# A change to a kernel

A Trainium2 kernel in raw Bass. Each change is traced through the code before it is run; then its result is given, and at the end why.

## The inputs

From the reference program:

~~~python
kernel_name = 'mk_macaron_d4_jaxref_r8_9af52e'
~~~

The reference program's inputs, by name, type and shape:

~~~text
L0_attn_x: float32 [2, 512, 256]
L0_attn_W_xy: float32 [512, 256]
L0_attn_ig_w: float32 [16, 16, 16]
L0_attn_ig_b: float32 [16, 16]
L0_attn_ag_w: float32 [16, 16, 16]
L0_attn_ag_b: float32 [16, 16]
L0_attn_a_param: float32 [256]
L0_attn_conv_w: float32 [4, 256]
L0_attn_conv_b: float32 [256]
L0_attn_W_resid: float32 [256, 256]
L0_ffn_w_gate: float32 [1024, 256]
L0_ffn_w_up: float32 [1024, 256]
L0_ffn_w_down: float32 [256, 1024]
L1_attn_ln_w: float32 [256]
L1_attn_ln_b: float32 [256]
L1_attn_W_in: float32 [256, 768]
L1_attn_b_in: float32 [768]
L1_attn_W_out: float32 [256, 256]
L1_attn_b_out: float32 [256]
L1_ffn_gate_w: float32 [8, 256]
L1_ffn_W: float32 [256, 256]
L1_ffn_atoms: float32 [64, 2048]
L1_ffn_expert_atom_weights: float32 [8, 64]
L1_ffn_importance: float32 [8, 2048]
L1_ffn_mask_idx: int32 [2048]
L2_attn_Wq: float32 [256, 256]
L2_attn_bq: float32 [256]
L2_attn_Wk: float32 [256, 256]
L2_attn_bk: float32 [256]
L2_attn_Wv: float32 [256, 256]
L2_attn_bv: float32 [256]
L2_attn_Wo: float32 [256, 256]
L2_attn_bo: float32 [256]
L2_ffn_Wr: float32 [8, 256]
L2_ffn_Wg: float32 [8, 176, 256]
L2_ffn_Wu: float32 [8, 176, 256]
L2_ffn_Wd: float32 [8, 256, 176]
L2_ffn_Wsg: float32 [352, 256]
L2_ffn_Wsu: float32 [352, 256]
L2_ffn_Wsd: float32 [256, 352]
L3_attn_W_Q: float32 [16, 128, 256]
L3_attn_W_K: float32 [16, 128, 256]
L3_attn_W_V: float32 [16, 128, 256]
L3_attn_W_O: float32 [16, 256, 128]
L3_ffn_weight: float32 [256, 256]
L3_ffn_bias: float32 [256]
~~~

## The kernel

This version passes the check below. Parts that the changes do not touch are left out, as marked.

~~~python
from contextlib import ExitStack
import numpy as np
import concourse.bass as bass
from concourse import mybir
ALU = mybir.AluOpType
ACT = mybir.ActivationFunctionType
AX_X = mybir.AxisListType.X
F32 = mybir.dt.float32
F32R = mybir.dt.float32r
BF16 = mybir.dt.bfloat16
I32 = mybir.dt.int32
U32 = mybir.dt.uint32
# ... lines 13 to 16 left out
TT = T // P
# ... lines 18 to 80 left out
def build(nc, a, out, stop=N_UNITS):
    with ExitStack() as ctx:
# ... lines 83 to 85 left out
        def sem(name):
            if name in REUSED:
                name = REUSED[name][0]
            if name not in sems:
                sems[name] = ctx.enter_context(nc.semaphore(name))
            return sems[name]
# ... lines 92 to 118 left out
        drh = sb("drh", [P, E * 2 * D + 2 * D], F32R)
        with ExitStack() as alias:
            wo_raw = alias.enter_context(nc.sbuf_tensor("wo_raw", [P, H * D], F32))
        drl = sb("drl", [P, E * 2 * D + 2 * D], F32R)
# ... lines 123 to 132 left out
        def f32(ap):
            return ap.bitcast(F32)
# ... lines 135 to 230 left out
        def units_done(eng, k):
            if (k + 1) // 2:
                eng.wait_ge(sem("x_res0"), 4 * ((k + 1) // 2))
# ... lines 234 to 243 left out
        def dr(at, n):
            return drh[:, at:at + n], drl[:, at:at + n]
        LN_AT = {u: u for u in range(N_UNITS)} | {20: 19, 19: 20}
        def dve_stats(v, u, tiles=range(TT)):
            if u >= stop:
                return
            b = u % 2
            if u < 2:
                v.wait_ge(sem(f"x_in{b}"), 16)
            else:
                v.wait_ge(sem(f"x_res{b}"), 4 * (u // 2))
            for i in tiles:
                v.bn_stats(stats[:, b, i, :], x[:, TT * b + i, :]).then_inc(sem("ln_stats"), 1)
            k = LN_AT[u]
            if tiles[-1] < TT - 1:
                return
            for i in range(TT):
                v.wait_ge(sem("ln_stats"), TT * k + i + 1)
                v.bn_aggr(mv[:, b, i, :], stats[:, b, i, :]).then_inc(sem("ln_aggr"), 1)
            v.wait_ge(sem("ln_aggr"), TT * (k + 1))
            if u in NORM_ACT:
                v.tensor_scalar(negm[:, b, :], mv[:, b, :, 0], -1.0, None, ALU.mult).then_inc(sem("ln_negm"), 1)
            v.tensor_scalar(veps[:, b, :], mv[:, b, :, 1], EPS, None, ALU.add).then_inc(sem("ln_veps"), 1)
# ... lines 267 to 277 left out
        def dve_norm(v, u, tiles=range(TT)):
            if u >= stop:
                return
            b = u % 2
            if u in NORM_ACT and not (KIND[u] == LIN1 and tiles[-1] == TT - 1):
                return
            if u not in NORM_ACT:
                v.wait_ge(sem("ln_rstd"), LN_AT[u] + 1)
                if u >= 2:
                    v.wait_ge(sem("ln_T"), 2 * (LN_AT[u - 2] + 1))
                for i in tiles:
                    v.tensor_scalar(xn[:, b, i, :], x[:, TT * b + i, :], mv[:, b, i, 0:1], rstd[:, b, i:i + 1],
                                    ALU.subtract, ALU.mult).then_inc(sem("ln_xn"), 1)
            if KIND[u] == LIN1 and tiles[-1] == TT - 1:
                for i in range(TT):
                    v.wait_ge(sem("ln_xn"), TT * u + i + 1)
                    v.bn_stats(l_st[:, 6 * i:6 * i + 6], xn[:, b, i, :]).then_inc(sem("l_stats"), 1)
                for i in range(TT):
                    v.wait_ge(sem("l_stats"), TT * b + i + 1)
                    v.bn_aggr(l_mv[:, 2 * i:2 * i + 2], l_st[:, 6 * i:6 * i + 6]).then_inc(sem("l_aggr"), 1)
# ... lines 298 to 305 left out
        def dve_ln(v, u):
            dve_stats(v, u)
            dve_norm(v, u)
# ... lines 309 to 362 left out
        def pe_warm(pe, n, bank):
            pe.wait_ge(sem("const_ob"), 1)
            for _ in range(n):
                pe.matmul(ps[:, bank, :], onesb[:, :], onesb[:, :].rearrange("p (o n) -> p o n", o=1).to_broadcast([P, TT, P]),
                          start=True, stop=True, skip_group_check=True)
# ... lines 368 to 436 left out
        def pool_resident(g, name, done_unit=None, pieces=None):
            cols, k = RES[name]
            n, at = cols // k, RES_AT[name]
            dh, dlo = {"wt": (drh, drl), "sh2": (whf, wlf)}.get(name, (rch, rcl))
# ... lines 441 to 514 left out
        def ffn_loop(eng, u, step, first, last):
            n = CHUNKS[KIND[u]]
            first()
# ... lines 518 to 525 left out
        def pe_ffn(pe, u):
# ... lines 527 to 536 left out
            def down(j, p, first=False, final=False):
                pe.wait_ge(sem("ffn_lo"), f0 + 1 + j)
                pe.wait_ge(sem("w_split"), r0 + 1 + j)
                if first:
                    units_done(pe, u)
                for t in range(TT):
                    last = mm3(pe, acc(t), (ffn_hh[:, p, t * P:(t + 1) * P], ffn_hl[:, p, t * P:(t + 1) * P]),
                               w(p, W_DOWN, D), first and t % 2 == 0, final)
# ... lines 545 to 547 left out
            def first():
# ... lines 549 to 553 left out
                down(0, 0, first=True)
# ... lines 555 to 566 left out
            ffn_loop(pe, u, step, first, last)
        def act_ffn(s, u):
# ... lines 569 to 580 left out
            def first():
# ... lines 582 to 588 left out
            ffn_loop(s, u, step, first, last)
        def dve_ffn(v, u):
# ... lines 591 to 604 left out
            def first():
                step(0, 0)
                step(1, 1)
                dve_stats(v, u + 1)
            def last(n):
                dve_norm(v, u + 1)
# ... lines 611 to 614 left out
            ffn_loop(v, u, step, first, last)
# ... lines 616 to 858 left out
        def dve_combine(v, u, part):
            b, m = u % 2, MOE2_AT[u] // 2
            late = u == 17
            for k in range(2):
                a_ = 2 * part + k
                v.wait_ge(sem(f"m_got{a_ % 4}"), 16 * (2 * (2 * m + b) + (1 if late else a_ // 4) + 1))
                if k:
                    v.wait_ge(*since("m_comb", 2 * TT * (2 * m + b) + a_))
                xt = x[:, TT * b + part, :]
                ins = v.scalar_tensor_tensor(out=xt, in0=m_late[:, a_, :] if late else m_gath[:, a_ % 4, :], scalar=m_w[:, b, part, k:k + 1], in1=xt,
                                             op0=ALU.mult, op1=ALU.add)
                ins.then_inc(sem("m_comb"), 1)
                if k:
                    v.wait_ge(*since("m_comb", 2 * TT * (2 * m + b) + a_ + 1))
                    v.sem_inc(sem(f"x_res{b}"), 1)
        def dve_moe2(v, u):
# ... lines 875 to 952 left out
                then(v.tensor_reduce(m_rs, m_ex, AX_X, ALU.add))
                settled()
                then(v.reciprocal(m_ri, m_rs))
                settled()
                then(v.scalar_tensor_tensor(out=m_w, in0=m_ex[:, :, :, 0:2], scalar=0.5,
                                            in1=m_ri.rearrange("p b (i o) -> p b i o", o=1).to_broadcast([P, NB, TT, 2]),
                                            op0=ALU.mult, op1=ALU.mult))
            def x_lo(n):
                v.wait_ge(*since("t_xhi", n + 1))
                if n >= 2:
                    v.wait_ge(*since("t_gu", n - 1))
                v.tensor_tensor(xt_full(xl, n), ps[:, 2 + n % 2, 0:D], f32(xt_full(xh, n)), ALU.subtract)\
                    .then_inc(sem("t_xlo"), 1)
            def h(n):
                v.wait_ge(*since("t_s", n + 1))
                if n >= 2:
                    v.wait_ge(*since("t_hT", n - 1))
                v.tensor_tensor(m_h[:, n % 2, 0:P], m_ts[:, n % 2, 0:P], ps[:, 4 + n % 2, FE:FE + P], ALU.mult)
                def twice(t):
                    return t.rearrange("p (o n) -> p o n", o=1).to_broadcast([P, 2, FE - P])
                v.tensor_tensor(m_h[:, n % 2, P:2 * P].rearrange("p (o n) -> p o n", o=2)[:, :, 0:FE - P],
                                twice(m_ts[:, n % 2, P:FE]), twice(ps[:, 4 + n % 2, FE + P:2 * FE]), ALU.mult)\
                    .then_inc(sem("t_h"), 1)
            def h_lo(n):
                v.wait_ge(*since("t_hhi", n + 1))
                if n >= 2:
                    v.wait_ge(*since("t_down", n - 1))
                v.tensor_tensor(m_hTl[:, n % 2, 0:P], ps[:, 6 + n % 2, 0:P], f32(m_hTh[:, n % 2, 0:P]), ALU.subtract)
                low = m_hTh[HF:P, n % 2, P:2 * P]
                v.tensor_tensor(low, ps[HF:P, 6 + n % 2, P:2 * P], f32(low), ALU.subtract).then_inc(sem("t_hlo"), 1)
            dve_stats(v, u + 1)
            top(0)
            v.memset(m_h[:, :, FE:D], 0.0).then_inc(sem("m_hpad"), 1)
            chunk_h(0, 0)
            index(0)
            chunk_lo(0, 0)
            dve_norm(v, u + 1)
            chunk_h(0, 1)
            chunk_lo(0, 1)
            place(0)
            chunk_h(0, 2)
            chunk_lo(0, 2)
            dve_T(v, u + 1)
            table(0)
            residual(0)
            top(1)
            chunk_h(1, 0)
            index(1)
            chunk_lo(1, 0)
            place(1)
            chunk_h(1, 1)
            chunk_lo(1, 1)
            table(1)
            chunk_h(1, 2)
            chunk_lo(1, 2)
            for n in range(n0 - 1, n0 + N2 + 1):
                if n + 1 < n0 + N2:
                    x_lo(n + 1)
                if n == n0 - 1:
                    residual(1)
                if n == n0 + 4:
                    weights()
                if n0 <= n < n0 + N2:
                    h(n)
                if n == n0 + N2 - 1:
# ... lines 1018 to 1033 stand in the diff
            g.wait_ge(sem("ln_xn"), TT * (u + 1))
            g.wait_ge(sem("m_xzero"), 16 * 8)
            for i in range(TT):
                for k in range(2):
                    c = 2 * i + k
                    g.indirect_dma_start(out=xs[b][:, :],
                                         out_offset=bass.IndirectOffsetOnAxis(ap=m_pos[:, b, c:c + 1], axis=0),
                                         in_=xn[:, b, i, :], in_offset=None).then_inc(sem(f"m_scat{b}"), 16)
        def pool_gather_y(g, u, half):
            b, q = u % 2, MOE2_AT[u]
            if half == 0:
                for p in range(2):
                    last = N2 * (q // 2) + NT * (b + 1)
                    g.wait_ge(*since(f"m_out{p}", 16 * ((last + 1 - p) // 2)))
                if b == 0:
                    g.wait_ge(*since("sh_lo", SH_CH * 2 * (q // 2 + 1)))
            for c in range(TT * half, TT * half + TT):
                if u < 17 and 2 * TT * q + c >= 4:
                    g.wait_ge(*since("m_comb", 2 * TT * q + c - 3))
                g.indirect_dma_start(out=m_late[:, c, :] if u == 17 else m_gath[:, c % 4, :], out_offset=None, in_=ys[b][:, :],
                                     in_offset=bass.IndirectOffsetOnAxis(ap=m_pos[:, b, c:c + 1], axis=0))\
                    .then_inc(sem(f"m_got{c % 4}"), 16)
        def pool_moe2(g, u):
            m = MOE2_AT[u] // 2
# ... lines 1058 to 1063 stand in the diff
            pool_gather_y(g, u, 1)
            pool_ln(g, u + 2)
        def pool_wo3(g):
            for k in range(4):
                at = slice(k * SLOT, (k + 1) * SLOT)
                g.wait_ge(*since("wo_raw", 16 * 4))
                g.tensor_scalar(drh[:, at], wo_raw[:, at], 1.0, 1.0, ALU.mult, ALU.mult).then_inc(sem("wo_hi"), 1)
                g.wait_ge(*since("wo_hi", k + 1))
                g.tensor_tensor(drl[:, at], wo_raw[:, at], f32(drh[:, at]), ALU.subtract).then_inc(sem("wo_lo"), 1)
        def sp_wo3(sp):
            units_done(sp, 16)
            for k in range(4):
                sp.dma_start(wo_raw[:, k * SLOT:(k + 1) * SLOT], a["wo3"][:, k * SLOT:(k + 1) * SLOT])\
                    .then_inc(sem("wo_raw"), 16)
        def sp_moe2(sp, u):
            m = MOE2_AT[u] // 2
            n0 = N2 * m
            def load(n):
                j, b = n % NT, (n - n0) // NT
                if j == 0:
                    sp.wait_ge(*since(f"m_scat{b}", 16 * 2 * TT * (m + 1)))
                    sp.wait_ge(*since("r2_logits", 2 * (m + 1)))
                if n >= 4:
                    sp.wait_ge(*since("t_x", n - 3))
                sp.dma_start(m_xs[:, n % 4, :], xs[b][j * P:(j + 1) * P, :]).then_inc(sem(f"m_in{n % 4}"), 16)
            def store(n):
                j, b = n % NT, (n - n0) // NT
                sp.wait_ge(*since("t_y", n + 1))
                sp.dma_start(ys[b][j * P:(j + 1) * P, :], m_y[:, n % 2, :]).then_inc(sem(f"m_out{n % 2}"), 16)
            for n in range(n0, n0 + 4):
                load(n)
            for n in range(n0, n0 + N2 + 3):
                if n + 4 < n0 + N2:
                    load(n + 4)
                if n - 3 >= n0:
                    store(n - 3)
                if m == 1 and n == n0 + N2:
                    sp.wait_ge(*since("t_x", n0 + N2))
                    sp.wait_ge(sem("x_res0"), 4 * 9)
                    sp.wait_ge(*since("sh_lo", SH_CH * 2 * NB))
                    for p in range(2):
                        sp_chunks(sp, 20, 0, p)
        FFN_UNITS = [u for u in range(N_UNITS) if KIND[u] == FFN0]
        RG_IG, RG_AG, RG_WR = 1024, 1280, 1536
        def pe_rglru(pe, u):
            if u % 2:
                return
            pe.wait_ge(sem("w_split"), RAW0["rglru"] + 2)
            def project(b):
                for m in range(4):
                    mm3c(pe, ps[:, RG_BANKS[b][m], :], [rc(c * 512 + m * P, P) for c in range(DC)],
                         [xT(b, c) for c in range(DC)]).then_inc(sem("rg_xy"), 1)
            def gates(b, c):
                pe.wait_ge(sem("rg_clo"), DC * b + c + 1)
                mm3(pe, ps[:, RG_BANKS[b][c], :], rc(RG_IG + c * P, P), (rg_ch[b][:, c, :], rg_cl[b][:, c, :]), True, True)\
                    .then_inc(sem("rg_gates"), 1)
                pe.wait_ge(sem("rg_gelu"), DC * b + c + 1)
                mm3(pe, ps[:, RG_BANKS[b][DC + c], :], rc(RG_AG + c * P, P), (rg_ch[b][:, c, :], rg_cl[b][:, c, :]),
                    True, True).then_inc(sem("rg_gates"), 1)
            def out(b):
                pe.wait_ge(sem("rg_glo"), DC * (b + 1))
                units_done(pe, u + b)
                for t in range(TT):
                    last = mm3c(pe, acc(t), [(rg_ch[b][:, c, t * P:(t + 1) * P], rg_cl[b][:, c, t * P:(t + 1) * P])
                                             for c in range(DC)], [rc(RG_WR + c * D, D) for c in range(DC)])
                    if t % 2:
# ... lines 1130 to 1141 left out
            pe_warm(pe, 6, 2)
            for name, count, n in (("rg_n", 3, 6), ("rg_m2", 1, 8), ("rg_m2", 2, 8), ("rg_m2", 4, 6), ("rg_in", 2, 8),
                                   ("rg_scan", 2, 6)):
                pe.wait_ge(sem(name), count)
                pe_warm(pe, n, 2)
            out(0)
            for name, count, n in (("rg_in", 4, 4), ("rg_scan", 4, 5)):
                pe.wait_ge(sem(name), count)
                pe_warm(pe, n, 2)
            out(1)
            pe.wait_ge(sem("x_res0"), 8)
            pe_warm(pe, 8, 2)
# ... lines 1154 to 1217 left out
        def dve_rglru(v, u):
# ... lines 1219 to 1267 left out
            dve_stats(v, u + 1)
            conv(0, 0)
            dve_norm(v, u + 1)
# ... lines 1271 to 1291 left out
            dve_stats(v, u + 2)
            dve_norm(v, u + 2)
            dve_residual(v, u + 1, 1.0, [("rg_out", 3), ("rg_out", 4)])
            dve_T(v, u + 2)
        def pe_moe1(pe, u):
# ... lines 1297 to 1302 left out
            def pair(k):
                for t in range(TT):
                    if not isinstance(k, int) or k > 0:
                        pe.wait_ge(sem("moe_acc"), 2 * TT * pairs * m - 2 * TT + 2 * t + 2 + k * 2 * TT)
                    for c in range(DC):
                        at = (c * E + k * 2) * D
                        r = drh[:, bass.ds(at, 2 * D)], drl[:, bass.ds(at, 2 * D)]
                        last = mm3(pe, ps[:, 2 + t, :], xTt(b, c, t), r, c == 0, c == DC - 1)
                    last.then_inc(sem("moe_mm"), 1)
                    if isinstance(k, int) and k == 0 and t == 0:
                        pe_logits_T(pe, u)
            pair(0)
            with pe.Fori(1, pairs) as k:
                pair(k)
            pe.wait_ge(sem("rt_step"), R_OPS * ROUTED.index(u) + 1)
            pe_T(pe, u + 1)
            units_done(pe, u)
            for t in range(TT):
                last = mm3c(pe, acc(t), [xTt(b, c, t) for c in range(DC)],
                            [dr(RES_AT["wt"] + c * D, D) for c in range(DC)])
                if t % 2:
                    last.then_inc(sem("moe_w"), 1)
        def act_moe1(s, u):
            act_router(s, u)
            if u in (10, 11):
                for e in range(4 * (u - 10), 4 * (u - 10) + 4):
                    act_expert_hi(s, 0, e)
            act_norm(s, u + 1)
            act_T(s, u + 1)
        def dve_moe1(v, u):
            b, m = u % 2, MOE_AT[u]
            pairs = E // 2
            dve_router(v, u, 0)
            stats_at = 0 if KIND[min(u + 1, N_UNITS - 1)] == LIN1 else 1
            for k in range(pairs):
                for t in range(TT):
                    v.wait_ge(sem("moe_mm"), TT * pairs * m + TT * k + t + 1)
                    for e in range(2):
                        n = 2 * TT * pairs * m + 2 * (TT * k + t) + e
                        if positive(n):
                            v.wait_ge(sem("moe_acc"), n)
                        xt = x[:, TT * b + t, :]
                        v.scalar_tensor_tensor(out=xt, in0=ps[:, 2 + t, e * D:(e + 1) * D],
                                               scalar=w_moe1[:, t, 2 * k + e:2 * k + e + 1], in1=xt,
                                               op0=ALU.mult, op1=ALU.add).then_inc(sem("moe_acc"), 1)
                    if k == stats_at:
                        dve_stats(v, u + 1, (t,))
                    if k == stats_at + 1:
                        dve_norm(v, u + 1, (t,))
                if k == 2 and KIND[min(u + 1, N_UNITS - 1)] == LIN1:
                    dve_norm2(v, u + 1)
            dve_T(v, u + 1)
            dve_residual(v, u, 0.5, [("moe_w", 2 * m + 1), ("moe_w", 2 * m + 2)])
        def pe_scale3(pe, u):
            b = u % 2
            pe_ready(pe, u)
            pe.wait_ge(sem("q3_ready"), 2)
            if u == 18:
                pe.wait_ge(*since("t_hlo", 2 * N2))
            for t in range(TT):
                n = 0
                for c in range(DC):
                    for half in xTt(b, c, t):
                        last = pe.matmul(acc(t), half, qt[:, c, :], start=(n == 0), stop=(n == 3))
                        n += 1
                if t % 2:
# ... lines 1369 to 1379 stand in the diff
                for p in range(2):
                    n, r = chunk_cols(20, p), RAW0[20] + p
                    s.wait_ge(sem(f"w_raw{p}"), 16 * (RAW0[20] // 2) + 16)
                    s.activation(wh[:, p, 0:n], raw[:, p, 0:n], ACT.Copy).then_inc(sem("w_hi"), 1)
                act_norm(s, 20)
                act_T(s, 20)
            if u == 22:
                act_T(s, 23)
        def dve_bias3(v, u):
            v.wait_ge(sem("const_in"), 16 * CONSTS)
            for t in range(TT):
                xt = x[:, TT * (u % 2) + t, :]
                v.scalar_tensor_tensor(out=xt, in0=bias3[:, :], scalar=0.5, in1=xt, op0=ALU.mult, op1=ALU.add)\
                    .then_inc(sem("f3_bias"), 1)
        def dve_residual3(v, u):
            m = F3_AT[u]
            v.wait_ge(*since("f3_bias", 4 * (m + 1)))
            dve_residual(v, u, 0.5, [("f3_out", 2 * m + 1), ("f3_out", 2 * m + 2)])
        def dve_ffn3(v, u):
            if u == 18:
                dve_bias3(v, 18)
                dve_residual3(v, 18)
                dve_stats(v, 20)
                for p in range(2):
                    n = chunk_cols(20, p)
                    v.wait_ge(sem("w_hi"), RAW0[20] + p + 1)
                    v.tensor_tensor(wl[:, p, 0:n], raw[:, p, 0:n], f32(wh[:, p, 0:n]), ALU.subtract)\
                        .then_inc(sem("w_split"), 1)
                dve_T(v, 20)
            if u >= 22:
                dve_stats(v, u + 1)
                dve_bias3(v, u)
                dve_norm(v, u + 1)
                dve_residual3(v, u)
                dve_T(v, u + 1)
        F3_AT = {u: n for n, u in enumerate(v for v in range(N_UNITS) if KIND[v] == FFN3)}
        L_Q, L_WO = 1024, 1792
        def pool_rsqrt(g, dst, src, n, name):
            g.tensor_tensor(dst, src, nhalf[:, 0:n], ALU.pow).then_inc(sem(name), 1)
        def pe_lin1(pe, u):
            b = u % 2
            pe.wait_ge(sem("w_split"), RAW0["lin1"] + 4)
            pe_ready(pe, u)
            for t in range(TT):
                mm3c(pe, ps[:, 2 + t, :], [xTt(b, c, t) for c in range(DC)], [rc(c * 2 * D, 2 * D) for c in range(DC)])\
                    .then_inc(sem("l_kvmm"), 1)
            for k in range(3):
                if k == 0:
                    units_done(pe, u)
                    pe_warm(pe, 9, 7)
                    pe.wait_ge(sem("l_kv"), TT * b + 3)
                mm3c(pe, ps[:, 2 + k, :], [rc(L_Q + (c * 3 + k) * P, P) for c in range(DC)],
                     [xT(b, c) for c in range(DC)]).then_inc(sem("l_qmm"), 1)
            pe_warm(pe, 5, 7)
            units_done(pe, u)
            pe.wait_ge(sem("l_prod"), TT * (b + 1))
            for c in range(DC):
                for t in range(TT):
                    last = pe.matmul(ps[:, 6, c:c + 1], lin_xn[:, b, t, c * P:(c + 1) * P], ones[:, 0:1],
                                     start=(t == 0), stop=(t == TT - 1))
            last.then_inc(sem("l_sum"), 1)
            pe_T(pe, u + 1)
            pe_warm(pe, 6, 7)
            pe.wait_ge(sem("l_qlo"), DC * (b + 1))
            for t in range(TT):
# ... lines 1445 to 1508 left out
            v.scalar_tensor_tensor(out=lin_qa[:, :], in0=ps[:, 2, :], scalar=lin_cols[:, 4:5], in1=lin_feat[:, 0, :],
                                   op0=ALU.add, op1=ALU.mult).then_inc(sem("l_qf"), 1)
            v.wait_ge(sem("l_qmm"), 3 * b + 2)
            v.scalar_tensor_tensor(out=lin_qb[:, :], in0=ps[:, 3, :], scalar=lin_cols[:, 5:6], in1=lin_feat[:, 1, :],
                                   op0=ALU.add, op1=ALU.mult).then_inc(sem("l_qb"), 1)
            v.wait_ge(sem("l_qf"), 4 * b + 1)
            v.wait_ge(sem("l_qb"), b + 1)
            v.tensor_tensor(lin_qa[:, :], lin_qa[:, :], lin_qb[:, :], ALU.add).then_inc(sem("l_qf"), 1)
            v.wait_ge(sem("l_sum"), b + 1)
            v.tensor_copy(lin_a, ps[:, 6, 0:DC]).then_inc(sem("l_a"), 1)
            v.wait_ge(sem("l_a"), b + 1)
            v.wait_ge(sem("l_qf"), 4 * b + 2)
            v.tensor_scalar(lin_qf[:, 0, :], lin_qa[:, :], lin_a[:, 0:1], None, ALU.mult).then_inc(sem("l_qf"), 1)
            v.wait_ge(sem("l_qmm"), 3 * b + 3)
            v.tensor_scalar(lin_qf[:, 1, :], ps[:, 4, :], lin_cols[:, 6:7], lin_a[:, 1:2], ALU.add, ALU.mult)\
                .then_inc(sem("l_qf"), 1)
            for c in range(DC):
                v.wait_ge(sem("l_qhi"), DC * b + c + 1)
                v.tensor_tensor(lin_ql[:, c, :], lin_qf[:, c, :], f32(lin_qh[:, c, :]), ALU.subtract)\
                    .then_inc(sem("l_qlo"), 1)
            dve_T(v, u + 1)
            v.wait_ge(sem("l_xb"), TT * (b + 1))
            dve_residual(v, u, 1.0, [("l_out", 2 * b + 1), ("l_out", 2 * b + 2)])
        A2_HEADS = {14: 0, 15: H}
        A3_HEADS = {20: 2 * H, 21: 3 * H}
        A2_FILL = {14: 0, 15: 4 + 3 * H}
        A3_FILL = {20: 2 * (4 + 3 * H), 21: 2 * (4 + 3 * H) + 7 * H}
        def pe_scores(pe, n, q, k):
            for i in range(TT):
                if positive(n * TT - TT + max(i, 1) + 1):
                    pe.wait_ge(sem("at_nmx"), n * TT - TT + max(i, 1) + 1)
                bank, at = S_AT[i]
                o = ps[:, bank, at:at + KEYS[i]]
                if isinstance(q(i), tuple):
                    last = mm3(pe, o, q(i), k(KEYS[i]), True, True)
                else:
                    last = pe.matmul(o, q(i), k(KEYS[i]), start=True, stop=True, skip_group_check=True)
                last.then_inc(sem("at_s"), 1)
        def dve_min(v, n, par, p, groups=((0, 1), (2,), (3,))):
            for tiles in groups:
                v.wait_ge(sem("at_s"), tiles[-1] + 1 + n * TT)
                if not isinstance(n, int):
                    v.sem_inc(sem("dve_turn"), 1)
                for i in tiles:
                    bank, at = S_AT[i]
                    v.tensor_tensor_reduce(p[:, par, P_AT[i]:P_AT[i + 1]], ps[:, bank, at:at + KEYS[i]],
                                           maskrow[:, T - KEYS[i]:T], 1.0, -NEG, ALU.add, ALU.min,
                                           h_nmx[:, par, i:i + 1]).then_inc(sem("at_nmx"), 1)
        def act_exp(s, n, par, scale, p, tiles=range(TT)):
            for i in tiles:
                s.wait_ge(sem("at_nmx"), max(i, 1) + 1 + n * TT)
                s.activation(p[:, par, P_AT[i]:P_AT[i + 1]], p[:, par, P_AT[i]:P_AT[i + 1]], ACT.Exp,
                             bias=h_nmx[:, par, i:i + 1], scale=scale, accum_out=h_sum[:, par, i:i + 1])\
                    .then_inc(sem("at_exp"), 1)
        def dve_rinv(v, n, par, parts=(0, 1)):
            for part in parts:
                sl = slice(0, TT - 1) if part == 0 else slice(TT - 1, TT)
                v.wait_ge(sem("at_exp"), TT - 1 + part + n * TT)
                v.reciprocal(h_inv[:, par, sl], h_sum[:, par, sl]).then_inc(sem("at_rinv"), 1)
        def pool_norm(g, n, par, p):
            for i in range(TT):
                if i in (0, TT - 1):
                    g.wait_ge(sem("at_rinv"), (1 if i == 0 else 2) + n * 2)
                    if not isinstance(n, int):
                        g.sem_inc(sem("pool_turn"), 1)
                pp = p[:, par, P_AT[i]:P_AT[i + 1]]
# ... lines 1575 to 1583 stand in the diff
                        at = PT_AT[kb] - PT_AT[blocks[0]] + (i - kb) * P
                        last = pe.transpose(ps[:, banks[f], at:at + P], p[:, par, P_AT[i] + kb * P:P_AT[i] + (kb + 1) * P],
                                            ident[:, :])
                last.then_inc(sem("at_fill"), 1)
        def pe_pv(pe, o, fill, v, pth, ptl, start, stop):
            for kb in range(TT):
                if kb < len(FILLS):
                    pe.wait_ge(sem("at_flo"), fill + kb + 1)
                r = slice(PT_AT[kb], PT_AT[kb + 1])
                last = mm3(pe, o[:, kb * P:T], v(kb), (pth[:, r], ptl[:, r]), start and kb == 0, stop and kb == TT - 1)
            return last
        def act_fill(s, fill, bank, dst, cols=T, **how):
            s.wait_ge(sem("at_fill"), fill + 1)
            func = ACT.Identity if how else ACT.Copy
            s.activation(dst, ps[:, bank, 0:cols], func, **how).then_inc(sem("at_fhi"), 1)
        def dve_fill(v, fill, bank, dst, hi, cols=T, bias=None, scale=None):
            v.wait_ge(sem("at_fhi"), fill + 1)
            if scale is not None:
                ins = v.scalar_tensor_tensor(out=dst, in0=ps[:, bank, 0:cols], scalar=scale, in1=f32(hi),
                                             op0=ALU.mult, op1=ALU.subtract)
            elif bias is None:
                ins = v.tensor_tensor(dst, ps[:, bank, 0:cols], f32(hi), ALU.subtract)
            else:
                ins = v.scalar_tensor_tensor(out=dst, in0=ps[:, bank, 0:cols], scalar=bias, in1=f32(hi),
                                             op0=ALU.add, op1=ALU.subtract)
            ins.then_inc(sem("at_flo"), 1)
        def pt_cols(f):
            return PT_AT[FILLS[f][0]], PT_AT[FILLS[f][-1] + 1]
        def a2_v(kb, j):
            lo = slice(j * P, j * P + P)
            return drh[:, kb * 8 * VS:(kb + 1) * 8 * VS][:, lo], drl[:, kb * 8 * VS:(kb + 1) * 8 * VS][:, lo]
        def a2_vslot(hi, kb):
            return (drh if hi else drl)[:, kb * 8 * VS:(kb + 1) * 8 * VS].rearrange("p (h n) -> p h n", h=8)[:, :, 0:HD2]
        def pe_att2(pe, u):
            b, n0, f0 = u % 2, A2_HEADS[u], A2_FILL[u]
            pe.wait_ge(sem("w_split"), RAW0["att2"] + 4)
            pe_ready(pe, u)
            for f in range(4):
                if f == 3:
                    pe_fill_start(pe, f0 + 1)
                at = (f % 2) * 512 + (f // 2) * P
                mm3c(pe, ps[:, f % 3, :], [rc(at + c * D, P) for c in range(DC)], [xT(b, c) for c in range(DC)])\
                    .then_inc(sem("at_fill"), 1)
            if u == 14:
                pe.wait_ge(*since("t_hlo", N2))
            else:
                units_done(pe, u)
            for t in range(TT):
                last = mm3c(pe, acc(t), [xTt(b, c, t) for c in range(DC)], [rc(1024 + c * D, D) for c in range(DC)])
                if t % 2:
                    last.then_inc(sem("a2_v"), 1)
            def scores(h):
                if h == 1:
                    pe.wait_ge(sem("a2_second"), 16 * 6 * (b + 1))
                else:
                    pe.wait_ge(sem(f"a2_stack{h % 2}"), 16 * 6 * ((n0 + h) // 2 + 1 - (h % 2) * (b + 1)))
                pe_scores(pe, n0 + h,
                          lambda i: a2_sq[0:3 * HD2, h % 2, i * P:(i + 1) * P], lambda n: a2_sk[0:3 * HD2, h % 2, 0:n])
            pe_warm(pe, 5, 3)
            scores(0)
            def context(h):
                if h % 8 == 0:
                    pe.wait_ge(sem("a2_vlo"), TT * (2 * b + h // 8 + 1))
                pe_pv(pe, ps[:, 6 + h // 8, :], f0 + 4 + 3 * h, lambda kb: a2_v(kb, h % 8), a2_pth, a2_ptl,
                      h % 8 == 0, h % 8 == 7).then_inc(sem("a2_pv"), 1)
            for h in range(H):
# ... lines 1650 to 1654 left out
                else:
                    pe_warm(pe, 9, 0)
                pe_transpose_p(pe, n0 + h, h % 2, a2_p, [0, 1, 2], [f - 2, f - 1, f] if h else [f0 + 4, f0 + 2, f0 + 3])
# ... lines 1658 to 1665 left out
        def act_att2(s, u):
# ... lines 1667 to 1671 left out
            s.wait_ge(sem("a2_vzero"), 6)
# ... lines 1673 to 1700 left out
        def dve_att2(v, u):
# ... lines 1702 to 1716 left out
            v.wait_ge(sem("a2_vzero"), 6)
# ... lines 1718 to 1722 left out
            for h in range(H):
                if u == 14 and h in (1, 2, 5, 6):
                    dve_combine(v, 13, (1, 2, 5, 6).index(h))
                if 7 <= h < 7 + TT:
                    dve_stats(v, u + 1, (h - 7,))
                if 12 <= h < 12 + TT:
                    dve_norm(v, u + 1, (h - 12,))
# ... lines 1730 to 1790 left out
            for dst, parts in ((a2_sq, (a2_qh, a2_qh, a2_ql)), (a2_sk, (a2_kh, a2_kl, a2_kh))):
                for k, src in enumerate(parts):
                    eng.dma_start(f32(dst[k * HD2:(k + 1) * HD2, h % 2, :]), f32(src[rows, h // 8, :]))\
                        .then_inc(sem(signal), 16)
        V_FILLS, BODY = 2, 14
        SIDE = {20: 19}
        def pair_fills(last):
            names = [("v", 0, 0), ("v", 0, 1)]
            for hh in range(2):
                if not (last and hh == 1):
                    names += [("q", hh, 0), ("k", hh, 0)]
                names += [("p", hh, f) for f in range(3)] + [("z", hh, 0)]
            banks = [1, 2, 0, 1, 2, 0, 1, 2] + ([0, 1, 0, 2] if last else [0, 1, 0, 1, 2, 0])
            seen = {2: -2, 0: -1, 1: -3}
            out_ = {}
            for place, (name, bank) in enumerate(zip(names, banks)):
                out_[name] = (place, bank, seen[bank])
                seen[bank] = place
            return out_
        def pe_att3(pe, u):
            b, n0, f0, r0 = u % 2, A3_HEADS[u], A3_FILL[u], RAW0[u]
            side = SIDE.get(u)
            def fill(base, place, bank, earlier):
                pe_fill_start(pe, base + earlier + 1)
            def qk(hh, banks, starts):
                for k in range(2):
                    pe_fill_start(pe, starts[k])
                    at = k * 2 * D + hh * P
                    mm3c(pe, ps[:, banks[k], :], [w(0, at + c * 2 * P) for c in range(DC)],
                         [xT(b, c) for c in range(DC)]).then_inc(sem("at_fill"), 1)
            def scores(n, fill_done):
                pe.wait_ge(sem("at_flo"), fill_done)
                pe_scores(pe, n, lambda i: (a3_qh[:, i * P:(i + 1) * P], a3_ql[:, i * P:(i + 1) * P]),
                          lambda k: (a3_kh[:, 0:k], a3_kl[:, 0:k]))
            def out_head(h, done, start=False, final=False):
                pe.wait_ge(sem("at_flo"), done)
                r = drh[:, bass.ds(h * D, D)], drl[:, bass.ds(h * D, D)]
                for t in range(TT):
                    last = mm3(pe, acc(t), (a3_zh[:, t * P:(t + 1) * P], a3_zl[:, t * P:(t + 1) * P]), r,
                               start and t % 2 == 0, final)
                    if final and t % 2:
                        last.then_inc(sem("a3_out"), 1)
            def pair(r, first=False, last=False):
                fills = pair_fills(last)
                base = f0 + 2 + r * BODY
                n = r * 2 + n0
                at = {k: base + v[0] for k, v in fills.items()}
                starts = {k: base + v[2] + 1 for k, v in fills.items()}
                bank = {k: v[1] for k, v in fills.items()}
                pe.wait_ge(sem("w_split"), r0 + 2 + r * 2)
                for f in range(2):
                    pe_fill_start(pe, starts["v", 0, f])
                    for t in (2 * f, 2 * f + 1):
                        m = mm3c(pe, ps[:, bank["v", 0, f], (t % 2) * D:(t % 2 + 1) * D], [xTt(b, c, t) for c in range(DC)],
                                 [w(1, c * 2 * P, 2 * P) for c in range(DC)])
                    m.then_inc(sem("at_fill"), 1)
                for hh in range(2):
                    done = last and hh == 1
                    if not done:
                        if hh == 1:
                            pe.wait_ge(sem("w_split"), r0 + 3 + r * 2)
                        qk(1 - hh, [bank["q", hh, 0], bank["k", hh, 0]], [starts["q", hh, 0], starts["k", hh, 0]])
                    if side and first and hh == 1:
                        pe_T(pe, side)
                    if first and hh == 0 and not side:
                        units_done(pe, u)
# ... lines 1857 to 1863 stand in the diff
                        scores(n + (hh + 1), at["k", hh, 0] + 1)
                    if side and first and hh == 1:
                        units_done(pe, u)
                        out_head(0, at["z", 0, 0] + 1, start=True)
                    pe_fill_start(pe, starts["z", hh, 0])
                    pe_pv(pe, ps[:, bank["z", hh, 0], :], at["p", hh, 0],
                          lambda kb: (a3_vh[:, kb, hh * P:(hh + 1) * P], a3_vl[:, kb, hh * P:(hh + 1) * P]),
                          a3_pth, a3_ptl, True, True).then_inc(sem("at_fill"), 1)
                return at
            pe_ready(pe, u)
            pe.wait_ge(sem("w_split"), r0 + 1)
            pe.wait_ge(*since("wo_lo", 4))
            qk(0, [2, 0], [f0 - 1, f0])
            scores(n0, f0 + 2)
            pair(0, first=True)
            with pe.Fori(1, H // 2 - 1) as r:
                pair(r)
            at = pair(H // 2 - 1, last=True)
            pe.wait_ge(sem("at_flo"), f0 + 7 * H - 1)
            pe_T(pe, u + 1)
            out_head(H - 1, at["z", 1, 0] + 1, final=True)
        def act_att3(s, u):
            b, n0, f0 = u % 2, A3_HEADS[u], A3_FILL[u]
            def pair(r, last=False, first=False):
                fills = pair_fills(last)
                base, n = f0 + 2 + r * BODY, r * 2 + n0
                def one(key, dst, cols=T, **how):
                    act_fill(s, base + fills[key][0], fills[key][1], dst, cols, **how)
                for f in range(2):
                    one(("v", 0, f), a3_vh[:, 2 * f:2 * f + 2, :].rearrange("p t n -> p (t n)"))
                for hh in range(2):
                    done = last and hh == 1
                    if not done:
                        one(("q", hh, 0), a3_qh[:, :], scale=-SCALE3)
                        one(("k", hh, 0), a3_kh[:, :])
                    if u in SIDE and first and hh == 1:
                        act_T(s, SIDE[u])
                    for f in range(3):
                        lo, hi = pt_cols(f)
                        one(("p", hh, f), a3_pth[:, lo:hi], hi - lo)
                    if not done:
                        act_exp(s, n + (hh + 1), 1 - hh, -1.0, a3_p)
                    one(("z", hh, 0), a3_zh[:, :])
                    if u in SIDE and first and hh == 0:
                        act_norm(s, SIDE[u])
            act_fill(s, f0, 2, a3_qh[:, :], scale=-SCALE3)
            act_fill(s, f0 + 1, 0, a3_kh[:, :])
            act_exp(s, n0, 0, -1.0, a3_p)
            pair(0, first=True)
            with s.Fori(1, H // 2 - 1) as r:
                pair(r)
            pair(H // 2 - 1, last=True)
            act_T(s, u + 1)
        def dve_att3(v, u):
            b, n0, f0 = u % 2, A3_HEADS[u], A3_FILL[u]
            side = SIDE.get(u)
            def pair(r, last=False, first=False):
                fills = pair_fills(last)
                base, n = f0 + 2 + r * BODY, r * 2 + n0
                def one(key, dst, src, cols=T, scale=None):
                    dve_fill(v, base + fills[key][0], fills[key][1], dst, src, cols, scale=scale)
                for f in range(2):
                    one(("v", 0, f), a3_vl[:, 2 * f:2 * f + 2, :].rearrange("p t n -> p (t n)"),
                        a3_vh[:, 2 * f:2 * f + 2, :].rearrange("p t n -> p (t n)"))
                for hh in range(2):
                    done = last and hh == 1
                    if side and first and hh == 0:
                        dve_combine(v, 17, 2)
                    if not done:
                        one(("q", hh, 0), a3_ql[:, :], a3_qh[:, :], scale=-SCALE3)
                    if side and first and hh == 0:
                        dve_combine(v, 17, 3)
                    if not done:
                        one(("k", hh, 0), a3_kl[:, :], a3_kh[:, :])
                    if side and first and hh == 1:
                        dve_bias3(v, side)
                        dve_T(v, side)
# ... lines 1941 to 1943 left out
                    if side and first and hh == 1:
                        dve_residual3(v, side)
                    if not done:
                        dve_min(v, n + (hh + 1), 1 - hh, a3_p)
                        if side and first and hh == 0:
                            dve_stats(v, side)
                        dve_rinv(v, n + (hh + 1), 1 - hh)
                    one(("z", hh, 0), a3_zl[:, :], a3_zh[:, :])
                    if first and hh == (1 if side else 0):
                        dve_stats(v, u + 1)
# ... lines 1954 to 1956 left out
            if side:
                dve_combine(v, 17, 0)
                dve_combine(v, 17, 1)
            dve_rinv(v, n0, 0)
            pair(0, first=True)
            with v.Fori(1, H // 2 - 1) as r:
                pair(r)
            dve_norm(v, u + 1)
# ... lines 1965 to 1967 left out
        def pool_att3(g, u):
            n0 = A3_HEADS[u]
            def pair(r, last=False, first=False):
                for hh in range(2):
# ... lines 1972 to 1974 left out
                    if u in SIDE and first and hh == 0:
                        pool_ln(g, SIDE[u])
                if first:
                    pool_ln(g, u + 1)
            pair(0, first=True)
# ... lines 1980 to 2013 left out
        def sp_zero_x(sp):
            sp.wait_ge(sem("m_zeros"), 1)
            for b in range(NB):
                for k in range(4):
                    sp.dma_start(xs[b].rearrange("(p r) d -> p (r d)", p=P)[:, k * 960:(k + 1) * 960], f32(drh[:, 0:960]))\
# ... lines 2019 to 2054 left out
        def delta_quarter(q):
# ... lines 2056 to 2058 left out
            return src, drh[:, at:at + 4 * D].rearrange("p (e r) -> p e r", e=4), \
                drl[:, at:at + 4 * D].rearrange("p (e r) -> p e r", e=4)
# ... lines 2061 to 2221 left out
        def pool_start(g):
# ... lines 2223 to 2225 left out
            g.memset(f32(drh[:, 0:960]), 0.0).then_inc(sem("m_zeros"), 1)
# ... lines 2227 to 2493 left out
~~~

## The check

Each version is built for the chip and then run in the instruction-level simulator with its race detector on. The run must end, and the outputs must be finite and agree with the reference within bounds. A version can fail by a data race, a semaphore race, a deadlock, NaN or inf, wrong values, a read of memory that it has not written, or a refusal by the build. The simulator fills memory that was never written with NaN and refuses most reads of bytes that still belong to an earlier tile.

## Change 1, to the kernel above

~~~diff
--- before.py
+++ after.py
@@ -1018,16 +1018,13 @@
                     dve_T(v, u + 2)
                 if n0 <= n - 1:
                     h_lo(n - 1)
-                if m == 0 and 6 <= n - n0 < 12:
-                    k = n - n0 - 6
-                    v.memset(f32((drh, drl)[k % 2][:, (k // 2) * 1536:(k // 2 + 1) * 1536]), 0.0).then_inc(sem("a2_vzero"), 1)
                 late = n - (n0 + NT)
-                if 4 <= late < 4 + TT:
-                    dve_combine(v, u, late - 4)
-                if 8 <= late < 8 + TT:
-                    dve_stats(v, u + 2, (late - 8,))
-                if 12 <= late < 14:
-                    dve_norm(v, u + 2, (2 * late - 24, 2 * late - 23))
+                if 5 <= late < 5 + TT:
+                    dve_combine(v, u, late - 5)
+                if 6 <= late < 6 + TT:
+                    dve_stats(v, u + 2, (late - 6,))
+                if 11 <= late < 13:
+                    dve_norm(v, u + 2, (2 * late - 22, 2 * late - 21))
         def pool_scatter_x(g, u):
             b, q = u % 2, MOE2_AT[u]
             g.wait_ge(*since("r2_pos", q + 1))
@@ -1058,6 +1055,9 @@
             pool_ln(g, u + 1)
             pool_scatter_x(g, u)
             pool_scatter_x(g, u + 1)
+            if m == 0:
+                for k in range(6):
+                    g.memset(f32((drh, drl)[k % 2][:, (k // 2) * 1536:(k // 2 + 1) * 1536]), 0.0).then_inc(sem("a2_vzero"), 1)
             if m == 1:
                 pool_wo3(g)
             pool_gather_y(g, u, 0)
@@ -1369,11 +1369,19 @@
                     last.then_inc(sem("f3_out"), 1)
         def pe_ffn3(pe, u):
             if u == 18:
+                pe_warm(pe, 8, 3)
+                pe.wait_ge(sem("x_res0"), 4 * 10)
+                pe_warm(pe, 13, 3)
                 pe_T(pe, 20)
+                pe_warm(pe, 6, 3)
             if u >= 22:
+                if u == 23:
+                    pe_warm(pe, 6, 3)
                 pe_ready(pe, u)
                 units_done(pe, u)
                 pe_scale3(pe, u)
+                if u == 22:
+                    pe_warm(pe, 8, 3)
                 pe_T(pe, u + 1)
         def act_ffn3(s, u):
             if u == 18:
@@ -1575,9 +1583,11 @@
                 g.tensor_scalar(pp, pp, h_inv[:, par, i:i + 1], 1.0, ALU.mult, ALU.mult).then_inc(sem("at_norm"), 1)
         def pe_fill_start(pe, earlier):
             pe.wait_ge(sem("at_flo"), earlier)
-        def pe_transpose_p(pe, n, par, p, banks, earlier):
+        def pe_transpose_p(pe, n, par, p, banks, earlier, warm=0):
             pe.wait_ge(sem("at_norm"), TT + n * TT)
             for f, blocks in enumerate(FILLS):
+                if warm and f == 1:
+                    pe_warm(pe, warm, 7)
                 pe_fill_start(pe, earlier[f])
                 for kb in blocks:
                     for i in range(kb, TT):
@@ -1857,7 +1867,7 @@
                     if not first or (hh == 1 and not side):
                         out_head(r * 2 + (hh - 1), (base if hh == 0 else at["z", 0, 0] + 1), start=first)
                     pe_transpose_p(pe, n + hh, hh, a3_p, [bank["p", hh, f] for f in range(3)],
-                                   [starts["p", hh, f] for f in range(3)])
+                                   [starts["p", hh, f] for f in range(3)], 11 if side and first and hh == 0 else 0)
                     if side and first and hh == 1:
                         pe_scale3(pe, side)
                     if not done:
~~~

### Trace

1. The diff, hunk by hunk.
- `dve_moe2`: removes six DVE memsets of `drh`/`drl` (semaphore `a2_vzero`). It moves `dve_combine` from `late` 4..7 to 5..8, `dve_stats(v, u + 2, ...)` from 8..11 to 6..9, and `dve_norm(v, u + 2, ...)` from 12..13 to 11..12. Touches `x`, `stats`, `m_got*`, `m_comb`, `x_res0`, `ln_stats`.
- `pool_moe2`: adds the six memsets on GpSimd for `m == 0`, with the same `a2_vzero` increments.
- `pe_ffn3`: adds `pe_warm` calls on bank 3 and a wait `x_res0 >= 40`.
- `pe_transpose_p`: new parameter `warm`, with `pe_warm(pe, warm, 7)` at `f == 1`.
- `pe_att3`: passes 11 or 0 for it.

2. Indices of the moved memsets. k = 0..5 selects `drh`, `drl` alternately at columns 0:1536, 1536:3072 and 3072:4608. The order and slices match the removed code. `g.memset(f32(drh[:, 0:960]), 0.0)` in `pool_start` already shows this operand form on GpSimd, and it is SBUF, so no PSUM rule is touched. Six increments meet `v.wait_ge(sem("a2_vzero"), 6)` and `s.wait_ge(sem("a2_vzero"), 6)`.

3. Can the GpSimd memset run while TensorE still reads the MoE weights in `drh`/`drl` for unit 11? The calls `dve_combine(v, 13, ...)` in unit 14 and `dve_combine(v, 17, ...)` in unit 20 place the two MoE2 pairs at 12/13 and 16/17, so `m == 0` has u = 12.
- The memsets follow `pool_scatter_x(g, 13)`, which holds `g.wait_ge(sem("ln_xn"), TT * (u + 1))` with u = 13, that is 56.
- The normalisation of unit 13 follows `dve_stats(v, 13)`, which waits `x_res1 >= 4 * 6`, the residual of unit 11.
- That residual waits on `moe_w`, incremented by the last `mm3c` of `pe_moe1`, after every pair. By the Trainium skill's TensorE page matmuls complete in program order, so the earlier reads are over.
The earlier zeroing DMAs out of `drh[:, 0:960]` are covered by `m_xzero >= 128` in the same function. This place is ordered.

4. The waits around the removed DVE memsets: the block had none of its own, so no wait disappears with it.

5. The moved combine. `late = n - (n0 + NT)`. The zeroing of `xs` covers 4 * 960 = 3840 elements per partition; with D = 256 this is 15 rows per partition, so 15 tiles per half and NT = 15. The `n` loop ends at n0 + N2, so `late` reaches 15, and every trigger (5..12) is met. The combine is later than before, so its `m_got` waits are no harder to satisfy.

6. The moved statistics, by hand for u = 12, in the order of the text: combine, then stats, then norm.
- late 5: `dve_combine(v, 12, 0)`.
- late 6: `dve_combine(v, 12, 1)`, then `dve_stats(v, 14, (0,))`.
- late 7: combine part 2, then stats tile 1.
- late 8: combine part 3, then stats tile 2.
- late 9: stats tile 3.
Tile by tile, the stats of tile i follow the combine of tile i by one trip. Does the wait inside `dve_stats` also count by tile?

7. It does not. `dve_stats` runs, for b = 14 % 2 = 0, `v.wait_ge(sem(f"x_res{b}"), 4 * (u // 2))`: `x_res0 >= 28`, whatever `tiles` holds. `u < 2` is false, and `u >= stop` is false for the full build.

8. How high can `x_res0` be at late 6? The counting rule is four per even unit: unit 2 waits 4, `units_done` waits `4 * ((k + 1) // 2)`, and `sp_moe2` waits `4 * 9` for units 0..16. Units 0, 2, 4, 6, 8, 10 give 24. Unit 12 gives its four in `dve_combine`, by `v.sem_inc(sem(f"x_res{b}"), 1)` once per part, when k = 1. After parts 0 and 1 the value is 26.

9. Can another engine supply the missing two? The inner `residual` of `dve_moe2` is left out. But four increments per unit already come from the four `dve_combine` parts, and 28 is the full total after unit 12. An extra source would push the total past the thresholds all other waits use. The two missing increments are parts 2 and 3, standing at late 7 and 8 on VectorE itself, behind the blocked wait. The queue is in order, so they are never reached.

10. The old placement confirms the count: stats began at late 8 and the last combine was at late 7, so 28 had been reached. `dve_combine(13)` and `dve_combine(17)` raise `x_res1`, not `x_res0`.

11. The remaining places. Norm tiles: late 11 gives `(0, 1)`, late 12 gives `(2, 3)`; all four are covered. In `pe_ffn3`, `x_res0 >= 40` asks for units 0..18, and `dve_ffn3` issues `dve_residual3(v, 18)` before `dve_T(v, 20)`, so that wait is not circular on the printed lines. The warm matmuls on banks 3 and 7 run in units 18 to 23; bank ownership there partly depends on lines left out, and they come after unit 12.

12. Weighing. The VectorE stop at late 6 of unit 12 holds on every schedule: it waits for `x_res0 >= 28` with 26 present, and only its own later instructions can raise it. Nothing printed fails earlier, since the memset move is ordered. VectorE should stop there, the other engines pile up behind it, and the run should end in a deadlock.

Verdict before the run: it deadlocks (chance of passing: 3 in 100).

### Result

The version deadlocked.

~~~text
DeadlockException: Deadlock detected!
simulate(): machine quiescent with 7 timeline(s) still parked — deadlock:
  Core 0: DVE waits for an instruction of its own.
  The program has branches, so an instruction said to be still to come may never run.
  Core 0: DVE is stuck at I-15491 (BNStats, kernel.py:256): x_res0 (Sem111) is 26 and must be >= 28. DVE I-15509 (EventSemaphore, just before kernel.py:256) would add 1, but comes 12 instructions after this wait, on the same engine; 21 more instructions would add to it.
  Core 0: PE is stuck at I-5899 (EventSemaphore, just before kernel.py:224): rg_clo (Sem178) is 27 and must be >= 28. DVE I-15494 (TensorTensor, kernel.py:964) would add 1, but comes 2 instructions after I-15491, where DVE is stuck; 36 more instructions would add to it.
  Core 0: PL is stuck at I-1439 (TensorTensor, kernel.py:315): ln_veps (Sem134) is 14 and must be >= 15. DVE I-15554 (TensorScalarPtr, kernel.py:266) would add 1, but comes 40 instructions after I-15491, where DVE is stuck; 9 more instructions would add to it.
  Core 0: ACT is stuck at I-12160 (EventSemaphore, just before kernel.py:814): rg_gates (Sem179) is 31 and must be >= 32. PE I-5919 (Matmult, kernel.py:226) would add 1, but comes 10 instructions after I-5899, where PE is stuck; 36 more instructions would add to it.
  Core 0: SP is stuck at I-328 (DMACopy, kernel.py:1092): rg_gelu (Sem121) is 25 and must be >= 26. ACT I-12167 (Activation, kernel.py:824) would add 1, but comes 5 instructions after I-12160, where ACT is stuck; 38 more instructions would add to it.
~~~

## Trying a fix

Steps 7 to 9 found this: DVE is stuck at BNStats on `x_res0` 26 against 28, and the adder 12 instructions later is its own. A repair can place the first `dve_stats(v, u + 2, ...)` after part 3, which the change puts at late 8.

~~~diff
--- before.py
+++ after.py
@@ -1022,6 +1022,6 @@
                 if 5 <= late < 5 + TT:
                     dve_combine(v, u, late - 5)
-                if 6 <= late < 6 + TT:
-                    dve_stats(v, u + 2, (late - 6,))
+                if 8 <= late < 8 + TT:
+                    dve_stats(v, u + 2, (late - 8,))
                 if 11 <= late < 13:
                     dve_norm(v, u + 2, (2 * late - 22, 2 * late - 21))
~~~

At late 8 the combine of part 3 is written before the stats, so `x_res0` has reached 28, and 36 for u = 16. Tile 3 falls at late 11, before the norm call of that trip; its `ln_rstd` wait, where taken, needs `pool_ln`, which waits only for the `ln_veps` just raised, as far as printed. The moved memsets look ordered. The remaining risk is the warm matmuls on banks 3 and 7, whose neighbours are partly left out. Chance of passing: 88 in 100.

The patched version passed the check.

The pass confirms that `x_res0` reaches its threshold once the statistics stand at `late` 8 to 11; the patched version was not run on a chip. The patch cures the fault. It gives up the earlier statistics, back at their old trips, while the later combine, the earlier `dve_norm`, the GpSimd memsets and the warm matmuls stay. The try's account of what `pool_ln` waits for rests on left-out lines. On GpSimd that call also stands behind `pool_gather_y(g, u, 1)`, whose printed `m_comb` waits need only parts 0 and 1, combined at `late` 5 and 6. No hunk was tested alone, so none is proven by itself.

## Why change 1 failed

The deciding rule: an engine cannot pass a wait that only its own later instructions satisfy. The Trainium skill's PSUM page calls VectorE's queue strict FIFO, so a chip would likely hang too (not run).

The trace in hindsight. The forecast of the trace was right: step 7 found that the wait counts the whole unit, and step 8's 24 + 2 = 26 against 28 is the message's pair. Steps 7 to 9 decide the case, and they hold.

Step 5's 15 tiles rest on D = 256, which is inferred, and step 9 reasons past the left-out `residual`; the reported 26 settles that no other source had added to it by then. Step 11's warm matmuls on banks 3 and 7 rest partly on left-out lines. The failing run stopped before them; they stay in the patched version, which passed, so the simulator accepts them, which settles nothing about a chip.

To carry over. When per-tile work is moved earlier inside an engine's loop, read the threshold of the wait inside the called helper: if it counts the whole unit, every increment it needs from that same engine must stand before the first tile's call.
